# A change to a kernel

A Trainium2 kernel in raw Bass. Each change is traced through the code before it is run; then its result is given, and at the end why.

## The inputs

From the reference program:

~~~python
kernel_name = 'mk_recurrent_d1_jaxref_r4_8a5df0'
~~~

The reference program's inputs, by name, type and shape:

~~~text
L0_attn_hidden_states: float32 [8, 512, 512]
L0_attn_Wqkv_w: float32 [4096, 512]
L0_attn_Wqkv_b: float32 [4096]
L0_attn_lambda_q1: float32 [128]
L0_attn_lambda_k1: float32 [128]
L0_attn_lambda_q2: float32 [128]
L0_attn_lambda_k2: float32 [128]
L0_attn_subln_w: float32 [256]
L0_attn_out_w: float32 [512, 2048]
L0_attn_out_b: float32 [512]
L0_ffn_weight: float32 [512, 512]
L0_ffn_bias: float32 [512]
~~~

## The kernel

This version passes the check below. Parts that the changes do not touch are left out, as marked.

~~~python
import math
from contextlib import ExitStack
import concourse.bass as bass
from concourse import mybir
F32 = mybir.dt.float32
F16 = mybir.dt.float16
BF16 = mybir.dt.bfloat16
I32 = mybir.dt.int32
ALU = mybir.AluOpType
ACT = mybir.ActivationFunctionType
AX = mybir.AxisListType
MAX_REDUCE = bass.bass_isa.ReduceOp.max
P = 128
B, S, HID = 8, 512, 512
NT = S // P
NC = HID // P
G = 4
CH = 4096
D = 128
E = 2 * D
QC, KC, VC = 0, 16, 24
OC = 16
STEPS = 8
NS = G * STEPS
LAYER = 1
LAMBDA_INIT = 0.8 - 0.6 * math.exp(-0.3 * LAYER)
EPS = 1e-5
EXP_MASK = 0x7F800000
X_SCALE = 16.0
# ... lines 30 to 35 stand in the diff
    steps = [[] for _ in range(NS)]
    for g in (1, 2, 3):
        for s in range(STEPS):
            kind, j = PROJ[s]
            steps[(g - 1) * STEPS + s].append((kind, g, j))
# ... lines 41 to 48 stand in the diff
        steps[last + 1] += [("xT", 0, 2), ("xT", 0, 3)]
# ... lines 50 to 55 stand in the diff
FILLS_B = sum(map(len, schedule(True, True)))
assert len(PROLOGUE) % 2 == 0 and FILLS_0 % 2 == 0 and FILLS_B % 2 == 0
HI_B = sum(t[0] in ("q", "k", "xT") for s in schedule(True, True) for t in s)
HI_PRO = sum(t[0] in ("q", "k", "xT") for t in PROLOGUE)
class Part:
    def __init__(self, eng, b, has_prev=True, has_next=True):
        self.b, self.prev, self.next = b, has_prev, has_next
        looped = not isinstance(b, int)
        keep = eng.snap if looped else (lambda v: v)
        self.step0 = keep(b * NS)
        if looped:
            self.fill0 = keep(b * FILLS_B + (len(PROLOGUE) + FILLS_0 - FILLS_B))
        else:
            self.fill0 = len(PROLOGUE) + (FILLS_0 + (b - 1) * FILLS_B if b else 0)
        self.v0 = keep(b * 8 + 2)
        self.hi0 = keep(b * HI_B + HI_PRO)
        self.blk0 = keep(b * NT)
        self.steps = schedule(has_prev, has_next)
        self.order = [t for s in self.steps for t in s]
        self.first = [sum(map(len, self.steps[:s])) for s in range(NS)]
    def fill(self, kind, g, j):
        if kind in ("q", "k", "v") and g == 0 and self is not None:
            return self.fill0 + (PROJ.index((kind, j)) - len(PROJ))
        return self.fill0 + self.order.index((kind, g, j))
def build(nc, x_d, wqkv_d, bqkv_d, lq1_d, lk1_d, lq2_d, lk2_d, sub_d, ow_d, ob_d, fw_d, fb_d, out_d):
# ... lines 81 to 83 left out
    with ctx:
        def sb(name, shape, dt):
            return ctx.enter_context(nc.sbuf_tensor(name, shape, dt))
        def sem(name):
            return ctx.enter_context(nc.semaphore(name))
# ... lines 89 to 99 left out
        xin = sb("xin", [P, NT, HID], F32)
        aq = sb("aq", [P, NT, HID], BF16)
        aqT = sb("aqT", [P, NC, P], BF16)
        gate = sb("gate", [P, NT, HID], F32)
        t1 = sb("t1", [P, HID], F32)
        t2 = sb("t2", [P, HID], F32)
        pp = sb("pp", [P, 2, S], F32)
        pT = sb("pT", [P, 2, S], F16)
        on = sb("on", [P, 2, E], F32)
        junk = sb("junk", [P, E], BF16)
# ... lines 110 to 122 stand in the diff
        bgrp = sb("bgrp", [P, G, 8], F32)
        bound = sb("bound", [P, G, 8], F32)
        scl = sb("scl", [P, G, 8], F32)
        bsc = sb("bsc", [P, G, 8], F32)
        ssc = sb("ssc", [P, 16], F32)
# ... lines 128 to 133 left out
        apart = small[:, 40:41]
# ... lines 135 to 141 left out
        sumsq = sb("sumsq", [P, 1], F32)
        norm = sb("norm", [P, 4], F32)
        stats = sb("stats", [P, 6], F32)
        mv = sb("mv", [P, 2], F32)
        rstd = sb("rstd", [P, 2], F32)
        am = sb("am", [P, 2, 16], F32)
        ps = ctx.enter_context(nc.psum_tensor("ps", [P, 8, 512], F32))
        fbank = [ps[:, 0, :], ps[:, 1, :]]
        sc_ps = ps[:, 2:4, :]
        pT_ps = ps[:, 4, :]
        oT_ps = ps[:, 5, :]
        o_ps = [ps[:, 6, 0:E], ps[:, 7, 0:E]]
# ... lines 154 to 159 left out
        ld_x = sem("ld_x")
        ld_res = sem("ld_res")
        res_free = sem("res_free")
# ... lines 163 to 165 left out
        su_red = sem("su_red")
        su_scale = sem("su_scale")
        su_exp = sem("su_exp")
        su_bT = sem("su_bT")
        su_pe = sem("su_pe")
# ... lines 171 to 176 stand in the diff
        recip_done = sem("recip_done")
        coef_done = sem("coef_done")
        comb_done = sem("comb_done")
        pT_done = sem("pT_done")
        pT_hi = sem("pT_hi")
        pT_lo = sem("pT_lo")
        pv_done = sem("pv_done")
        sq_done = sem("sq_done")
# ... lines 185 to 191 left out
        oT_lo = sem("oT_lo")
        fill_done = sem("fill_done")
# ... lines 194 to 196 left out
        v_lo = sem("v_lo")
# ... lines 198 to 201 left out
        stat1 = sem("stat1")
        stat2 = sem("stat2")
        veps = sem("veps")
        rstd_done = sem("rstd_done")
        xn_done = sem("xn_done")
        q_link = sem("q_link")
        q_done = sem("q_done")
        block = ctx.enter_context(nc.Block())
        def wait(eng, s, value):
            if isinstance(value, int) and value <= 0:
                return
            eng.wait_ge(s, value)
        def slot(n):
            base = heads if n < 8 else qkv
# ... lines 216 to 231 left out
        def _(sp):
            sp.dma_start(bnat[0:32, :], bqkv_d.rearrange("(c p) -> c p", p=P)).then_inc(ld_small, 16)
            sp.dma_start(bnat[32:34, :], sub_d.rearrange("(c p) -> c p", p=P)).then_inc(ld_small, 16)
            def load_w(n):
                c = tile_chunk(n)
                sp.dma_start(slot(n), wqkv_d[c * P:(c + 2) * P, :].rearrange("(a p) h -> p a h", p=P))\
# ... lines 238 to 240 left out
            for n, v in enumerate((lq1_d, lk1_d, lq2_d, lk2_d)):
                sp.dma_start(pp[:, 0, n * D:(n + 1) * D], v.partition_broadcast(P)).then_inc(ld_lam, 16)
            sp.dma_start(vbias[:].rearrange("p g e -> p (g e)"),
                         bqkv_d[VC * P:CH].partition_broadcast(P)).then_inc(ld_bias, 16)
            sp.dma_start(obias[:], ob_d.partition_broadcast(P)).then_inc(ld_bias, 16)
            sp.dma_start(fbias[:], fb_d.partition_broadcast(P)).then_inc(ld_bias, 16)
            for n in range(4, 16):
                load_w(n)
            sp.dma_start(gate[:], fw_d.rearrange("(k p) h -> p k h", p=P)).then_inc(ld_fw, 16)
            sp.dma_start(xin[:], x_v[0]).then_inc(ld_x, 16)
            for n in range(8):
                sp.wait_ge(su_req, n // 4 + 2)
                sp.wait_ge(su_pe, 2 * (n + 1))
                nb, half = n // 2, n % 2
                sp.dma_start(slot(n), ow_d[nb * P:(nb + 1) * P, half * 1024:(half + 1) * 1024]
                             .rearrange("p (a n) -> p a n", a=2)).then_inc(ld_ow[n], 16)
            def store(part, k, blk0):
                sp.dma_start(xres[:], x_v[part, :, k, :]).then_inc(ld_res, 16)
                wait(sp, summed, blk0 + k + 1)
                sp.dma_start(out_v[part, :, k, :], res[:]).then_inc(res_free, 16)
            def body(part):
                if part.next:
                    wait(sp, fill_done, part.fill0 - len(PROJ))
                    wait(sp, q_done, part.blk0 + (NT + NT))
                    sp.dma_start(xin[:], x_v[part.b + 1]).then_inc(ld_x, 16)
                if part.prev:
                    for k in range(NT):
                        store(part.b - 1, k, part.blk0 - NT)
            batches(sp, body)
            for k in range(NT):
                store(B - 1, k, (B - 1) * NT)
            sp.wait_ge(res_free, 16 + 16 * B * NT)
        @block.tensor
        def _(pe):
            mm, tr = nc.tensor.matmul, nc.tensor.transpose
            def split3(out, pairs):
                n = len(pairs)
                for j, ((ah, al), (bh, bl)) in enumerate(pairs):
                    mm(out, ah, bh, start=j == 0, stop=False)
                    mm(out, ah, bl, start=False, stop=False)
                    last = mm(out, al, bh, start=False, stop=j == n - 1)
                return last
            def fill(part, kind, g, j, n, parity):
# ... lines 284 to 290 left out
                elif kind == "v":
# ... lines 292 to 298 left out
                elif kind == "xT":
                    for a in range(NC):
                        last = tr(bank[:, a * P:(a + 1) * P], xin[:, j, a * P:(a + 1) * P], ident[:])
                elif kind == "aT":
                    half = bank.bitcast(BF16)
                    for a in range(NC):
                        last = tr(half[:, a * P:(a + 1) * P], aq[:, j, a * P:(a + 1) * P], identb[:])
                elif kind == "ffn":
                    for a in range(NC):
                        last = mm(bank, aqT[:, a, :], wffn[:, a, :], start=a == 0, stop=a == NC - 1)
# ... lines 309 to 312 left out
                last.then_inc(fill_done, 1)
            def scores(g, s, step):
                i, h = s // 2, s % 2
                w = (i + 1) * P
                wait(pe, exp_done, step)
                for m in range(2):
                    q, k = qT[g % 2], kT[g % 2]
                    tok = slice(i * P, w)
                    out = sc_ps[:, m, 0:w]
# ... lines 322 to 328 stand in the diff
                h = s % 2
                wait(pe, on_done, step + 1)
                for e in range(2):
                    last = tr(oT_ps[:, (2 * h + e) * P:(2 * h + e + 1) * P], on[:, h, e * P:(e + 1) * P], ident[:])
                if h == 1:
                    last.then_inc(oT_done, 1)
            def attend(g, s, step):
                i = s // 2
                wait(pe, pT_hi, step + 1)
                wait(pe, pT_lo, step + 1)
                wait(pe, on_done, step - 1)
                v = vv[g % 2]
                split3(o_ps[s % 2], [((pT[:, 0, k * P:(k + 1) * P], pT[:, 1, k * P:(k + 1) * P]),
                                      (v[:, 0, k, :], v[:, 1, k, :])) for k in range(i + 1)])\
# ... lines 343 to 349 stand in the diff
                pe.wait_ge(ld_w[t], 16)
                for a in range(2):
                    wait(pe, su_free, n - 7)
                    for c in range(NC):
                        last = tr(ps[:, n % 8, c * P:(c + 1) * P], slot(t)[:, a, c * P:(c + 1) * P], ident[:])
                    last.then_inc(su_pe, 1)
                    n += 1
            for k in range(NT):
                pe.wait_ge(q_done, k + 1)
                wait(pe, su_free, n - 7)
                half = ps[:, n % 8, :].bitcast(BF16)
                for c in range(NC):
                    last = tr(half[:, c * P:(c + 1) * P], aq[:, k, c * P:(c + 1) * P], identb[:])
                last.then_inc(su_pe, 1)
                n += 1
            for t in range(8):
                pe.wait_ge(ld_ow[t], 16)
                for a in range(2):
                    wait(pe, su_free, n - 7)
                    for c in range(4):
                        last = tr(ps[:, n % 8, c * P:(c + 1) * P], slot(t)[:, a, c * P:(c + 1) * P], ident[:])
# ... lines 371 to 373 left out
            for n, (kind, g, j) in enumerate(PROLOGUE):
                if kind == "xT":
                    pe.wait_ge(xn_done, j + 1)
# ... lines 377 to 379 left out
            pe.wait_ge(fill_free, len(PROLOGUE) - 4)
            scores(0, 0, 0)
            def body(part):
                for s in range(NS):
                    g, r = s // STEPS, s % STEPS
                    step = part.step0 + s
                    if s + 1 < NS or part.next:
                        g1, r1 = (s + 1) // STEPS % G, (s + 1) % STEPS
                        if r1 < 2:
                            nxt = part.fill0 + (len(part.order) - len(PROJ)) if s + 1 == NS else \
                                part.fill("k", g1, 0)
                            if g1 == 0:
                                wait(pe, fill_free, nxt + (4 if r1 == 0 else 6))
                            else:
                                wait(pe, fill_free, part.fill("q", g1, 1 if r1 == 0 else 3) + 1)
                        scores(g1, r1, step + 1)
                    wait(pe, comb_done, step + 1)
                    for k in range(r // 2 + 1):
                        last = tr(pT_ps[:, k * P:(k + 1) * P], pp[:, 0, k * P:(k + 1) * P], ident[:])
                    last.then_inc(pT_done, 1)
                    for a, (kind, gg, j) in enumerate(part.steps[s]):
                        local = part.first[s] + a
                        if kind == "xT":
                            wait(pe, xn_done, part.blk0 + (NT + j + 1))
                        elif kind == "k" and gg == 0 and j == 0:
                            wait(pe, fill_free, part.fill0 + (part.order.index(("xT", 0, NT - 1)) + 1))
                        elif kind == "aT":
# ... lines 407 to 430 stand in the diff
            run = nc.scalar.activation
            act.wait_ge(su_req, 1)
            run(lamv[:, 2:4], lamv[:, 0:2], ACT.Exp).then_inc(su_exp, 1)
            n = 0
            hi = 0
            for t in range(16):
                g, kind = t // 4, t % 4
                act.wait_ge(su_scale, g + 1)
                for a in range(2):
                    act.wait_ge(su_pe, n + 1)
                    c = tile_chunk(t) + a
                    run(wqkv[:, 0, :, c * P:(c + 1) * P], ps[:, n % 8, :].rearrange("p (a n) -> p a n", a=NC),
                        ACT.Copy, scale=scl[:, g, 2 * kind + a:2 * kind + a + 1]).then_inc(su_hi, 1)
                    n += 1
            n += NT
            act.wait_ge(su_scale, G + 1)
            for t in range(8):
                nb, half = t // 2, t % 2
                for a in range(2):
                    act.wait_ge(su_pe, n + 1)
                    v = ps[:, n % 8, :].rearrange("p (c e n) -> p e c n", c=2, e=2)
                    c0 = half * 8 + a * 4
                    w = wout[:, 0, c0:c0 + 4, nb * P:(nb + 1) * P].rearrange("p (c e) n -> p e c n", e=2)
                    for e in range(2):
                        last = run(w[:, e], v[:, e], ACT.Copy, scale=subs[:, e:e + 1])
                    last.then_inc(su_hi, 1)
                    n += 1
            def fill(part, kind, g, j, n, parity, nhi, nv, blk):
                bank = fbank[parity]
                if kind in ("q", "k"):
                    act.wait_ge(fill_done, n + 1)
                    run(dst(kind, g, j, 0), bank, ACT.Identity, bias=bsc[:, g, scol(kind, g, j):scol(kind, g, j) + 1])\
                        .then_inc(fill_hi, 1)
                elif kind == "xT":
                    act.wait_ge(fill_done, n + 1)
                    run(xT[:, 0, :, j * P:(j + 1) * P], bank.rearrange("p (a n) -> p a n", a=NC),
                        ACT.Copy, scale=X_SCALE).then_inc(fill_hi, 1)
                elif kind == "v":
                    act.wait_ge(fill_free, n + 1)
                    run(vv[g % 2][:, 0, 2 * j:2 * j + 2, :], v32[:], ACT.Copy).then_inc(v_hi, 1)
                elif kind == "ffn":
                    act.wait_ge(fill_free, n + 1)
                    run(t2[:], t1[:], ACT.Tanh, scale=0.5).then_inc(tanh_done, 1)
            def exps(g, s, step):
                w = (s // 2 + 1) * P
                wait(act, ebias_done, step + 1)
                for m in range(2):
                    c = 4 * g + 2 * (s % 2) + m
                    last = run(pp[:, m, 0:w], sc_ps[:, m, 0:w], ACT.Exp, bias=ebias[:, m:m + 1],
                               scale=ssc[:, c:c + 1], accum_out=psum_l[:, s % 2, m:m + 1])
                last.then_inc(exp_done, 1)
            def normalised(s, step):
                wait(act, norm_done, step + 1)
                run(on[:, s % 2, :], o_ps[s % 2], ACT.Copy, scale=norm[:, 2:3]).then_inc(on_done, 1)
            def heads_hi(g, i, pair):
                wait(act, oT_done, pair + 1)
                run(oT[:, 0, 4 * g:4 * g + 4, i * P:(i + 1) * P], oT_ps.rearrange("p (c n) -> p c n", c=4), ACT.Copy)\
                    .then_inc(oT_hi, 1)
            for n, (kind, g, j) in enumerate(PROLOGUE):
                fill(None, kind, g, j, n, n % 2, 0, 0, 0)
            exps(0, 0, 0)
            def body(part):
                pair0 = part.step0 // 2 if isinstance(part.step0, int) else act.snap(part.b * (NS // 2))
                for s in range(NS):
                    g, r = s // STEPS, s % STEPS
                    step = part.step0 + s
                    if s or part.prev:
                        normalised((s - 1) % STEPS, step - 1)
                    w = (r // 2 + 1) * P
                    wait(act, pT_done, step + 1)
                    run(pT[:, 0, 0:w], pT_ps[:, 0:w], ACT.Copy, scale=sigma).then_inc(pT_hi, 1)
                    if s + 1 < NS or part.next:
                        exps((s + 1) // STEPS % G, (s + 1) % STEPS, step + 1)
# ... lines 504 to 514 stand in the diff
        @block.vector
        def _(dve):
            ts, tt, stt = nc.vector.tensor_scalar, nc.vector.tensor_tensor, nc.vector.scalar_tensor_tensor
            links = [0]
            def link(ins):
                links[0] += 1
                ins.then_inc(su_link, 1)
                dve.wait_ge(su_link, links[0])
            def power_scale(out, value, power):
# ... lines 524 to 545 stand in the diff
                last = nc.vector.tensor_copy(bgrp[:, :, col:col + c1 // G],
                                             bT[:, c0:c0 + c1].rearrange("p (g c) -> p g c", g=G))
            link(last)
            link(stt(out=babs[:], in0=bgrp[:], scalar=-1.0, in1=bgrp[:], op0=ALU.mult, op1=ALU.max))
            def scan(g):
                for t in range(4 * g, 4 * g + 4):
                    dve.wait_ge(ld_w[t], 16)
                    last = nc.vector.tensor_reduce(out=amax[:, g, 2 * (t % 4):2 * (t % 4) + 2], in_=slot(t),
                                                   axis=AX.X, op=ALU.max, apply_absolute_value=True)
                link(last)
                stt(out=bound[:, g, :], in0=amax[:, g, :], scalar=float(HID), in1=babs[:, g, :],
                    op0=ALU.mult, op1=ALU.add).then_inc(su_req, 1)
            def scales(g):
                dve.wait_ge(su_red, g + 1)
                v6, v7 = amax[:, g, 6:7], amax[:, g, 7:8]
                link(tt(v6, v6, v7, ALU.max))
                link(nc.vector.tensor_copy(v7, v6))
                power_scale(scl[:, g, :], amax[:, g, :], 10)
                ts(bsc[:, g, :], bgrp[:, g, :], X_SCALE, None, ALU.mult)
                for m in range(4):
                    last = tt(ssc[:, 4 * g + m:4 * g + m + 1], scl[:, g, 2 + m:3 + m],
                              scl[:, g, m % 2:m % 2 + 1], ALU.mult)
                link(last)
                tt(bsc[:, g, :], bsc[:, g, :], scl[:, g, :], ALU.mult).then_inc(su_scale, 1)
            def low(t, n):
                g, kind = t // 4, t % 4
                for a in range(2):
                    dve.wait_ge(su_hi, n + a + 1)
                    c = tile_chunk(t) + a
                    stt(out=wqkv[:, 1, :, c * P:(c + 1) * P], in0=ps[:, (n + a) % 8, :].rearrange("p (a n) -> p a n", a=NC),
                        scalar=scl[:, g, 2 * kind + a:2 * kind + a + 1], in1=wqkv[:, 0, :, c * P:(c + 1) * P],
                        op0=ALU.mult, op1=ALU.subtract).then_inc(su_free, 1)
            dve.wait_ge(ld_lam, 64)
            for m in range(2):
                last = tt(pp[:, 1, m * D:(m + 1) * D], pp[:, 0, 2 * m * D:(2 * m + 1) * D],
                          pp[:, 0, (2 * m + 1) * D:(2 * m + 2) * D], ALU.mult)
            link(last)
            nc.vector.tensor_reduce(out=lamv[:, 0:2], in_=pp[:, 1, 0:2 * D].rearrange("p (m d) -> p m d", m=2),
                                    axis=AX.X, op=ALU.add).then_inc(su_req, 1)
            scan(0)
            for g in range(G):
                scales(g)
                if g + 1 < G:
                    scan(g + 1)
# ... lines 590 to 597 stand in the diff
                nc.vector.tensor_copy(wffn[:, :, k * P:(k + 1) * P],
                                      ps[:, n % 8, :].bitcast(BF16)[:, 0:512].rearrange("p (a n) -> p a n", a=NC))\
                    .then_inc(su_free, 1)
            for t in range(8):
                dve.wait_ge(ld_ow[t], 16)
                last = nc.vector.tensor_reduce(out=oamax[:, t:t + 1], in_=slot(t), axis=AX.XY, op=ALU.max,
                                               apply_absolute_value=True)
            link(last)
            nc.vector.tensor_reduce(out=otmp[:, 1:2], in_=bT[:, 32:34], axis=AX.X, op=ALU.max, apply_absolute_value=True)
            nc.vector.tensor_reduce(out=otmp[:, 0:1], in_=oamax[:, 0:8], axis=AX.X, op=ALU.max).then_inc(su_req, 1)
            dve.wait_ge(su_red, G + 1)
            link(tt(otmp[:, 4:5], otmp[:, 2:3], otmp[:, 3:4], ALU.mult))
            power_scale(otmp[:, 5:6], otmp[:, 4:5], 14)
            link(nc.vector.reciprocal(otmp[:, 6:7], otmp[:, 5:6]))
            ts(cout, otmp[:, 6:7], 0.5 / ON_SCALE, None, ALU.mult)
            ts(subs, bT[:, 32:34], otmp[:, 5:6], 1.0 - LAMBDA_INIT, ALU.mult, ALU.mult).then_inc(su_scale, 1)
            dve.wait_ge(su_exp, 1)
            link(tt(lamv[:, 4:5], lamv[:, 2:3], lamv[:, 3:4], ALU.subtract))
            link(ts(lamv[:, 5:6], lamv[:, 4:5], LAMBDA_INIT, None, ALU.add))
            link(ts(neglam, lamv[:, 5:6], -1.0, None, ALU.mult))
            link(tt(lamv[:, 6:7], lamv[:, 5:6], neglam, ALU.max))
            link(ts(lamv[:, 7:8], lamv[:, 6:7], float(S), 1.0, ALU.mult, ALU.add))
            power_scale(sigma, lamv[:, 7:8], 14)
            link(ts(eg, scl[:, :, 6], sigma, None, ALU.mult))
            link(tt(eg, eg, eg, ALU.mult))
            link(ts(eg, eg, EPS * (X_SCALE / ON_SCALE) ** 2, None, ALU.mult))
            link(nc.vector.reciprocal(ssc[:], ssc[:]))
            link(ts(ssc[:], ssc[:], float(D) ** -0.5 / X_SCALE ** 2, None, ALU.mult))
            dve.wait_ge(ld_bias, 48)
            ts(obias[:], obias[:], 0.5, None, ALU.mult)
            for g in range(G):
                last = ts(vbias[:, g, :], vbias[:, g, :], scl[:, g, 6:7], X_SCALE, ALU.mult, ALU.mult)
# ... lines 630 to 632 left out
            for t in range(8):
                nb, half = t // 2, t % 2
                for a in range(2):
                    n = 36 + 2 * t + a
                    dve.wait_ge(su_hi, n - NT + 1)
                    v = ps[:, n % 8, :].rearrange("p (c e n) -> p e c n", c=2, e=2)
                    c0 = half * 8 + a * 4
                    w = [wout[:, part, c0:c0 + 4, nb * P:(nb + 1) * P].rearrange("p (c e) n -> p e c n", e=2)
                         for part in range(2)]
                    for e in range(2):
# ... lines 643 to 660 stand in the diff
                    dve.wait_ge(fill_hi, nhi + 1)
                    c = scol(kind, g, j)
                    stt(out=dst(kind, g, j, 1), in0=bank, scalar=bsc[:, g, c:c + 1], in1=dst(kind, g, j, 0),
                        op0=ALU.add, op1=ALU.subtract).then_inc(fill_free, 1)
                elif kind == "xT":
                    dve.wait_ge(fill_hi, nhi + 1)
                    tok = slice(j * P, (j + 1) * P)
                    stt(out=xT[:, 1, :, tok], in0=bank.rearrange("p (a n) -> p a n", a=NC), scalar=X_SCALE,
                        in1=xT[:, 0, :, tok], op0=ALU.mult, op1=ALU.subtract).then_inc(fill_free, 1)
                elif kind == "v":
                    dve.wait_ge(fill_done, n + 1)
                    wait(dve, v_lo, nv)
                    tt(v32[:], bank.rearrange("p (a e) -> p a e", a=2),
                       vbias[:, g, :].unsqueeze(1).broadcast_to([P, 2, E]), ALU.add).then_inc(fill_free, 1)
                elif kind == "aT":
                    dve.wait_ge(fill_done, n + 1)
                    nc.vector.tensor_copy(aqT[:].rearrange("p a n -> p (a n)"), bank.bitcast(BF16)[:, 0:HID])\
                        .then_inc(fill_free, 1)
                elif kind == "ffn":
                    dve.wait_ge(fill_done, n + 1)
                    tt(t1[:], bank, fbias[:], ALU.add).then_inc(fill_free, 1)
                else:
                    dve.wait_ge(fill_done, n + 1)
                    wait(dve, res_free, nout)
                    stt(out=res[:], in0=bank, scalar=cout, in1=obias[:], op0=ALU.mult, op1=ALU.add)\
                        .then_inc(fill_free, 1)
            def gating(k, part):
                wait(dve, tanh_done, part.blk0 + (k + 1))
                if part.prev:
                    wait(dve, gated, part.blk0)
                stt(out=gate[:, k, :], in0=t2[:], scalar=1.0, in1=t1[:], op0=ALU.add, op1=ALU.mult)\
                    .then_inc(gate_done, 1)
            def maxima(g, s, step):
# ... lines 694 to 699 stand in the diff
                tt(ebias[:], negmax[:], ssc[:, c:c + 2], ALU.mult).then_inc(ebias_done, 1)
            def combine(s, step):
                w = (s // 2 + 1) * P
                l = psum_l[:, s % 2, :]
                wait(dve, exp_done, step + 1)
                nc.vector.reciprocal(coef[:, 0:1], l[:, 1:2]).then_inc(recip_done, 1)
                wait(dve, recip_done, step + 1)
                ts(coef[:, 1:2], l[:, 0:1], coef[:, 0:1], neglam, ALU.mult, ALU.mult).then_inc(coef_done, 1)
                wait(dve, coef_done, step + 1)
                stt(out=pp[:, 0, 0:w], in0=pp[:, 1, 0:w], scalar=coef[:, 1:2], in1=pp[:, 0, 0:w],
                    op0=ALU.mult, op1=ALU.add).then_inc(comb_done, 1)
            def heads_lo(g, i, pair):
                wait(dve, oT_hi, pair + 1)
                tok = slice(i * P, (i + 1) * P)
                tt(oT[:, 1, 4 * g:4 * g + 4, tok], oT_ps.rearrange("p (c n) -> p c n", c=4),
# ... lines 715 to 722 stand in the diff
                nhi += kind != "v"
            maxima(0, 0, 0)
            combine(0, 0)
# ... lines 726 to 732 stand in the diff
                    g, r = s // STEPS, s % STEPS
                    step = part.step0 + s
                    more = s + 1 < NS or part.next
                    if more:
                        maxima((s + 1) // STEPS % G, (s + 1) % STEPS, step + 1)
                    w = (r // 2 + 1) * P
# ... lines 739 to 783 stand in the diff
                pool.wait_ge(su_req, g + 2)
                nc.gpsimd.partition_all_reduce(amax[:, g, :], bound[:, g, :], P, MAX_REDUCE).then_inc(su_red, 1)
            pool.wait_ge(su_req, G + 2)
            nc.gpsimd.partition_all_reduce(otmp[:, 2:4], otmp[:, 0:2], P, MAX_REDUCE).then_inc(su_red, 1)
            def root(n):
                wait(pool, stat2, n + 1)
                pt(rstd[:, 0:1], mv[:, 1:2], eps, ALU.add).then_inc(veps, 1)
                wait(pool, veps, n + 1)
                pt(rstd[:, 1:2], rstd[:, 0:1], minushalf, ALU.pow).then_inc(rstd_done, 1)
            for k in range(NT):
                root(k)
            def v_low(g, j, nv):
                pool.wait_ge(v_hi, nv + 1)
                pt(vv[g % 2][:, 1, 2 * j:2 * j + 2, :], v32[:], vv[g % 2][:, 0, 2 * j:2 * j + 2, :],
                   ALU.subtract).then_inc(v_lo, 1)
            for j in range(2):
                v_low(0, j, j)
            def finish(k, n, free):
                wait(pool, fill_free, free)
                wait(pool, gate_done, n + 1)
                pt(res[:], res[:], gate[:, k, :], ALU.mult).then_inc(gated, 1)
                wait(pool, gated, n + 1)
                wait(pool, ld_res, (n + 1) * 16)
                pt(res[:], res[:], xres[:], ALU.add).then_inc(summed, 1)
            def body(part):
                nv = 0
                for s in range(NS):
                    g, r = s // STEPS, s % STEPS
                    step = part.step0 + s
                    for a, (kind, gg, j) in enumerate(part.steps[s]):
                        if kind == "v":
                            v_low(gg, j, part.v0 + nv)
# ... lines 816 to 823 stand in the diff
                    wait(pool, l2_done, step + 1)
                    pt(norm[:, 3:4], norm[:, 0:1], eg[:, g:g + 1], ALU.mult).then_inc(eps_done, 1)
                    wait(pool, eps_done, step + 1)
                    wait(pool, sq_done, step + 1)
                    pt(norm[:, 1:2], norm[:, 3:4], sumsq[:, 0:1], ALU.add).then_inc(var_done, 1)
# ... lines 829 to 836 stand in the diff
        "L0_ffn_weight", "L0_ffn_bias"]
def kernel(**inputs):
    import numpy as _np
    import concourse.bacc as _bacc
# ... lines 841 to 844 left out
    for name in _INS:
        a = _np.ascontiguousarray(inputs[name])
        arrays[f"in_{name}"] = a
        args.append(nc.dram_tensor(f"in_{name}", a.shape, _mybir.dt.from_np(a.dtype), kind="ExternalInput").ap())
    args.append(nc.dram_tensor("out_x", (B, S, HID), F32, kind="ExternalOutput").ap())
# ... lines 850 to 852 left out
~~~

## The check

Each version is built for the chip and then run in the instruction-level simulator with its race detector on. The run must end, and the outputs must be finite and agree with the reference within bounds. A version can fail by a data race, a semaphore race, a deadlock, NaN or inf, wrong values, a read of memory that it has not written, or a refusal by the build. The simulator fills memory that was never written with NaN and refuses most reads of bytes that still belong to an earlier tile. The race detector takes semaphore waits and drains, with what follows from them, as order. Queue order serves between TensorE's matmuls and transposes, except in the row-tile case below; on another engine it does not order a compute instruction's write after an earlier compute instruction's read, whatever the distance. It also counts as data races, when nothing orders them, two engines on one PSUM bank and 32-partition quadrant, reads included; two matmuls from different row tiles of one tiling mode into one bank and quadrant; and two Pool instructions in which different Q7 cores both read or both write the same 16 partitions, the cores being counted from each operand's start partition. A wait on an engine's compute instruction covers its earlier compute instructions. Most reads of SBUF or PSUM bytes last written under another tensor's name are refused, padding included.

## Change 1, to the kernel above

~~~diff
--- before.py
+++ after.py
@@ -30,6 +30,9 @@
 ON_SCALE = 2.0 ** 11
 SQ_SCALE = 2.0 ** -4 / ON_SCALE
 MASKED = -2.0 ** 126
+QUANT = 8
+PREP = 3 + QUANT
+PREP_STEPS = range(10, 24)
 ROUND = 0.75 * 2.0 ** 23
 PROJ = [("k", 0), ("k", 1), ("q", 0), ("q", 1), ("q", 2), ("q", 3), ("v", 0), ("v", 1)]
 def schedule(has_prev, has_next):
@@ -41,8 +44,10 @@
     for k in range(NT):
         if has_prev:
             steps[2 * k + 1].append(("out", 0, k))
-        steps[STEPS + 2 * k].append(("aT", 0, k))
-        steps[STEPS + 2 * k + 1].append(("ffn", 0, k))
+        a = (STEPS + 2 * k) if has_next else 3 * STEPS + (0, 1, 2, 4)[k]
+        f = (STEPS + 2 * k + 1) if has_next else 3 * STEPS + (1, 2, 4, 6)[k]
+        steps[a].append(("aT", 0, k))
+        steps[f].insert(0, ("ffn", 0, k))
     if has_next:
         last = 3 * STEPS
         steps[last] += [("xT", 0, 0), ("xT", 0, 1)]
@@ -50,6 +55,9 @@
         at = [2, 2, 3, 4, 5, 6, 6, 7]
         for s, (kind, j) in zip(at, PROJ):
             steps[last + s].append((kind, 0, j))
+    else:
+        for k in range(NT - 1):
+            steps[3 * STEPS + 2 * k + 3].append(("last", 0, k))
     return steps
 PROLOGUE = [("xT", 0, k) for k in range(NT)] + [(kind, 0, j) for kind, j in PROJ]
 FILLS_0 = sum(map(len, schedule(False, True)))
@@ -110,13 +118,14 @@
         v32 = sb("v32", [P, 2, E], F32)
         res = sb("res", [P, HID], F32)
         xres = sb("xres", [P, HID], F32)
+        q1, q2 = res, xres
         ident = sb("ident", [P, P], F32)
         identb = sb("identb", [P, P], BF16)
-        maskb = sb("maskb", [P, P], BF16)
+        mask = sb("mask", [P, P], F32)
         vbias = sb("vbias", [P, G, E], F32)
         obias = sb("obias", [P, HID], F32)
         fbias = sb("fbias", [P, HID], F32)
-        bnat = sb("bnat", [34, P], F32)
+        bnat = t1[0:34, 0:P]
         bT = sb("bT", [P, 34], F32)
         amax = sb("amax", [P, G, 8], F32)
         babs = sb("babs", [P, G, 8], F32)
@@ -171,6 +180,7 @@
         su_hi = sem("su_hi")
         su_free = sem("su_free")
         scores_done = sem("scores_done")
+        mask_done = sem("mask_done")
         max_done = sem("max_done")
         ebias_done = sem("ebias_done")
         exp_done = sem("exp_done")
@@ -322,7 +332,6 @@
                     qh, ql = q[:, 0, 2 * h + m, tok], q[:, 1, 2 * h + m, tok]
                     mm(out, qh, k[:, 0, m, 0:w], start=True, stop=False)
                     mm(out, qh, k[:, 1, m, 0:w], start=False, stop=False)
-                    mm(sc_ps[:, m, i * P:w], identb[:], maskb[:], start=False, stop=False)
                     last = mm(out, ql, k[:, 0, m, 0:w], start=False, stop=True)
                 last.then_inc(scores_done, 1)
             def transpose_o(s, step):
@@ -343,7 +352,7 @@
                     .then_inc(pv_done, 1)
             pe.wait_ge(consts, 6)
             pe.wait_ge(ld_small, 32)
-            tr(ps[:, 7, 0:34], bnat[:, :], ident[0:34, 0:34]).then_inc(su_bT, 1)
+            tr(ps[:, 7, 0:34], bnat, ident[0:34, 0:34]).then_inc(su_bT, 1)
             pe.wait_ge(su_link, 1)
             n = 0
             for t in range(16):
@@ -407,24 +416,26 @@
                             wait(pe, q_done, part.blk0 + (NT + j + 1))
                         elif kind == "ffn":
                             wait(pe, fill_free, part.fill("aT", 0, j) + 1)
+                        elif kind == "last":
+                            wait(pe, oT_lo, part.pair0 + (G - 1) * NT + j + 1)
                         elif kind == "out":
                             wait(pe, oT_lo, part.pair0 - (NT - j - 1))
                         fill(part, kind, gg, j, part.fill0 + local, local % 2)
+                    if r in (0, 4):
+                        wait(pe, v_lo, part.v0 + (2 * g - 2 + (1 if r == 0 else 2)))
+                    attend(g, r, step)
                     if s or part.prev:
                         if r % 2 == 1:
                             wait(pe, oT_lo, part.pair0 + (s - 1) // 2)
                         transpose_o((s - 1) % STEPS, step - 1)
-                    if r in (0, 4):
-                        wait(pe, v_lo, part.v0 + (2 * g - 2 + (1 if r == 0 else 2)))
-                    attend(g, r, step)
             def with_pairs(part):
                 part.pair0 = part.step0 // 2 if isinstance(part.step0, int) else pe.snap(part.b * (NS // 2))
                 body(part)
             batches(pe, with_pairs)
             transpose_o(STEPS - 1, B * NS - 1)
-            for k in range(NT):
+            for k in range(NT - 1, NT):
                 wait(pe, oT_lo, (B - 1) * (NS // 2) + (G - 1) * NT + k + 1)
-                n = len(PROLOGUE) + FILLS_0 + (B - 2) * FILLS_B + len(sum(schedule(True, False), [])) + k
+                n = len(PROLOGUE) + FILLS_0 + (B - 2) * FILLS_B + len(sum(schedule(True, False), []))
                 fill(None, "out", 0, k, n, n % 2)
         @block.scalar
         def _(act):
@@ -504,11 +515,11 @@
                     for a, (kind, gg, j) in enumerate(part.steps[s]):
                         local = part.first[s] + a
                         fill(part, kind, gg, j, part.fill0 + local, local % 2, 0, 0, 0)
+                    wait(act, pv_done, step + 1)
+                    run(junk[:], o_ps[r % 2], ACT.Square, scale=SQ_SCALE, accum_out=sumsq[:, 0:1]).then_inc(sq_done, 1)
                     if (s or part.prev) and s % 2 == 0:
                         before = (s - 1) % NS
                         heads_hi(before // STEPS, before % STEPS // 2, pair0 + (s // 2 - 1))
-                    wait(act, pv_done, step + 1)
-                    run(junk[:], o_ps[r % 2], ACT.Square, scale=SQ_SCALE, accum_out=sumsq[:, 0:1]).then_inc(sq_done, 1)
             batches(act, body)
             normalised(STEPS - 1, B * NS - 1)
             heads_hi(G - 1, NT - 1, B * NS // 2 - 1)
@@ -524,22 +535,32 @@
                 link(ts(value, value, 2.0 ** -30, None, ALU.max))
                 link(ts(value.bitcast(I32), value.bitcast(I32), EXP_MASK, None, ALU.bitwise_and))
                 link(ts(out.bitcast(I32), value.bitcast(I32), -1.0, float((254 + power) << 23), ALU.mult, ALU.add))
-            def quantise(src, out, n):
-                base = n * 6 if isinstance(n, int) else n
-                blk = lambda v: v.rearrange("p (a n) -> p a n", n=32)
+            def quantise(op, src, out, base):
+                def blk(v):
+                    return v.rearrange("p (a n) -> p a n", n=32)
                 pw = am[:, 1, :].unsqueeze(2).broadcast_to([P, 16, 32])
-                def chained(ins, k):
-                    ins.then_inc(q_link, 1)
-                    wait(dve, q_link, base + k)
-                ts(t1[:].bitcast(I32), src.bitcast(I32), EXP_MASK, None, ALU.bitwise_and)
-                chained(nc.vector.tensor_reduce(out=am[:, 0, :], in_=blk(src), axis=AX.X, op=ALU.max,
-                                                apply_absolute_value=True), 1)
-                chained(ts(am[:, 1, :].bitcast(I32), am[:, 0, :].bitcast(I32), EXP_MASK, None, ALU.bitwise_and), 2)
-                chained(stt(out=blk(t1[:]), in0=pw, scalar=0.25, in1=blk(t1[:]), op0=ALU.mult, op1=ALU.max), 3)
-                chained(stt(out=t2[:], in0=t1[:], scalar=ROUND, in1=src, op0=ALU.mult, op1=ALU.add), 4)
-                chained(stt(out=t2[:], in0=t1[:], scalar=-ROUND, in1=t2[:], op0=ALU.mult, op1=ALU.add), 5)
-                chained(stt(out=blk(t2[:]), in0=pw, scalar=1.5, in1=blk(t2[:]), op0=ALU.mult, op1=ALU.min), 6)
-                stt(out=blk(out), in0=pw, scalar=-1.5, in1=blk(t2[:]), op0=ALU.mult, op1=ALU.max).then_inc(q_done, 1)
+                if op:
+                    wait(dve, q_link, base + op)
+                if op == 0:
+                    ins = ts(q1[:].bitcast(I32), src.bitcast(I32), EXP_MASK, None, ALU.bitwise_and)
+                elif op == 1:
+                    ins = nc.vector.tensor_reduce(out=am[:, 0, :], in_=blk(src), axis=AX.X, op=ALU.max,
+                                                  apply_absolute_value=True)
+                elif op == 2:
+                    ins = ts(am[:, 1, :].bitcast(I32), am[:, 0, :].bitcast(I32), EXP_MASK, None, ALU.bitwise_and)
+                elif op == 3:
+                    ins = stt(out=blk(q1[:]), in0=pw, scalar=0.25, in1=blk(q1[:]), op0=ALU.mult, op1=ALU.max)
+                elif op == 4:
+                    ins = stt(out=q2[:], in0=q1[:], scalar=ROUND, in1=src, op0=ALU.mult, op1=ALU.add)
+                elif op == 5:
+                    ins = stt(out=q2[:], in0=q1[:], scalar=-ROUND, in1=q2[:], op0=ALU.mult, op1=ALU.add)
+                elif op == 6:
+                    ins = stt(out=blk(q2[:]), in0=pw, scalar=1.5, in1=blk(q2[:]), op0=ALU.mult, op1=ALU.min)
+                else:
+                    ins = stt(out=blk(out), in0=pw, scalar=-1.5, in1=blk(q2[:]), op0=ALU.mult, op1=ALU.max)
+                    ins.then_inc(q_done, 1)
+                    return
+                ins.then_inc(q_link, 1)
             dve.wait_ge(su_bT, 1)
             link(nc.vector.tensor_copy(bT[:], ps[:, 7, 0:34]))
             for c0, c1, col in ((KC, 8, 0), (QC, 16, 2), (VC, 8, 6)):
@@ -590,8 +611,10 @@
                 for t in range(4 * g, 4 * g + 4):
                     low(t, 2 * t)
             dve.wait_ge(ld_fw, 16)
+            dve.wait_ge(res_free, 16)
             for k in range(NT):
-                quantise(gate[:, k, :], aq[:, k, :], k)
+                for op in range(QUANT):
+                    quantise(op, gate[:, k, :], aq[:, k, :], k * (QUANT - 1))
             for k in range(NT):
                 n = 32 + k
                 dve.wait_ge(su_pe, n + 1)
@@ -643,18 +666,24 @@
                         last = stt(out=w[1][:, e], in0=v[:, e], scalar=subs[:, e:e + 1], in1=w[0][:, e],
                                    op0=ALU.mult, op1=ALU.subtract)
                     last.then_inc(su_free, 1)
-            def statistics(k, n, loaded):
-                if k == 0:
-                    wait(dve, ld_x, loaded)
-                nc.vector.bn_stats(stats[:], xin[:, k, :]).then_inc(stat1, 1)
-                wait(dve, stat1, n + 1)
-                nc.vector.memset(apart, 0.0)
-                nc.vector.bn_aggr(mv[:], stats[:]).then_inc(stat2, 1)
-            def normalise(k, n, qbase):
-                wait(dve, rstd_done, n + 1)
-                ts(xin[:, k, :], xin[:, k, :], mv[:, 0:1], rstd[:, 1:2], ALU.subtract, ALU.mult).then_inc(xn_done, 1)
-                wait(dve, xn_done, n + 1)
-                quantise(xin[:, k, :], aq[:, k, :], qbase)
+            def prepare(k, op, n, loaded, base):
+                if op == 0:
+                    if k == 0:
+                        wait(dve, ld_x, loaded)
+                    nc.vector.bn_stats(stats[:], xin[:, k, :]).then_inc(stat1, 1)
+                elif op == 1:
+                    wait(dve, stat1, n + 1)
+                    nc.vector.memset(apart, 0.0)
+                    nc.vector.bn_aggr(mv[:], stats[:]).then_inc(stat2, 1)
+                elif op == 2:
+                    wait(dve, rstd_done, n + 1)
+                    ts(xin[:, k, :], xin[:, k, :], mv[:, 0:1], rstd[:, 1:2], ALU.subtract, ALU.mult).then_inc(xn_done, 1)
+                else:
+                    if op == 3:
+                        wait(dve, xn_done, n + 1)
+                        if k == 0:
+                            wait(dve, res_free, 16 * (n - NT + 1))
+                    quantise(op - 3, xin[:, k, :], aq[:, k, :], base)
             def fill(kind, g, j, n, parity, nhi, nv, nout):
                 bank = fbank[parity]
                 if kind in ("q", "k"):
@@ -694,6 +723,9 @@
                 w = (s // 2 + 1) * P
                 c = 4 * g + 2 * (s % 2)
                 wait(dve, scores_done, step + 1)
+                diag = sc_ps[:, :, w - P:w]
+                tt(diag, diag, mask[:].unsqueeze(1).broadcast_to([P, 2, P]), ALU.add).then_inc(mask_done, 1)
+                wait(dve, mask_done, step + 1)
                 nc.vector.tensor_reduce(out=negmax[:], in_=sc_ps[:, :, 0:w], axis=AX.X, op=ALU.max, negate=True)\
                     .then_inc(max_done, 1)
                 wait(dve, max_done, step + 1)
@@ -715,8 +747,8 @@
                    oT[:, 0, 4 * g:4 * g + 4, tok], ALU.subtract).then_inc(oT_lo, 1)
             dve.wait_ge(su_pe, 36)
             for k in range(NT):
-                statistics(k, k, 16)
-                normalise(k, k, NT + k)
+                for op in range(PREP):
+                    prepare(k, op, k, 16, (NT + k) * (QUANT - 1))
             nhi = 0
             for n, (kind, g, j) in enumerate(PROLOGUE):
                 fill(kind, g, j, n, n % 2, nhi, j, 0)
@@ -726,7 +758,18 @@
             def body(part):
                 looped = not isinstance(part.b, int)
                 pair0 = dve.snap(part.b * (NS // 2)) if looped else part.b * (NS // 2)
-                quant0 = dve.snap(part.b * (6 * NT) + 12 * NT) if looped else None
+                ql = QUANT - 1
+                quant0 = dve.snap(part.b * (ql * NT) + 2 * ql * NT) if looped else (part.b + 2) * ql * NT
+                preps = [0]
+                def prepare_some(s, slot):
+                    if not part.next or s not in PREP_STEPS:
+                        return
+                    slots = 3 * len(PREP_STEPS)
+                    until = (3 * (s - PREP_STEPS[0]) + slot + 1) * PREP * NT // slots
+                    while preps[0] < until:
+                        k, op = divmod(preps[0], PREP)
+                        prepare(k, op, part.blk0 + (NT + k), (part.b + 2) * 16, quant0 + ql * k)
+                        preps[0] += 1
                 nhi = nv = 0
                 gates = []
                 for s in range(NS):
@@ -739,45 +782,41 @@
                     wait(dve, pT_hi, step + 1)
                     stt(out=pT[:, 1, 0:w], in0=pT_ps[:, 0:w], scalar=sigma, in1=pT[:, 0, 0:w],
                         op0=ALU.mult, op1=ALU.subtract).then_inc(pT_lo, 1)
+                    if s % 2 == 1 and (s > 2 or part.prev):
+                        before = (s - 3) % NS
+                        heads_lo(before // STEPS, before % STEPS // 2, pair0 + ((s - 1) // 2 - 1))
+                    prepare_some(s, 0)
                     if more:
                         combine((s + 1) % STEPS, step + 1)
+                    prepare_some(s, 1)
                     for k in gates:
                         gating(k, part)
                     gates = []
                     for a, (kind, gg, j) in enumerate(part.steps[s]):
                         local = part.first[s] + a
-                        nout = part.b * (16 * NT) + 16 * (j - NT + 1)
+                        nout = part.b * (16 * NT) + 16 * (j + 1 - (0 if kind == "last" else NT))
                         fill(kind, gg, j, part.fill0 + local, local % 2, part.hi0 + nhi,
                              part.v0 + nv, nout)
                         nhi += kind in ("q", "k", "xT")
                         nv += kind == "v"
                         if kind == "ffn":
                             gates.append(j)
-                    if (s or part.prev) and s % 2 == 0:
-                        before = (s - 1) % NS
-                        heads_lo(before // STEPS, before % STEPS // 2, pair0 + (s // 2 - 1))
-                    if part.next and g == 2:
-                        k = r // 2
-                        if r % 2 == 0:
-                            statistics(k, part.blk0 + (NT + k), (part.b + 2) * 16)
-                        else:
-                            normalise(k, part.blk0 + (NT + k),
-                                      quant0 + 6 * k if looped else part.b * NT + 2 * NT + k)
+                    prepare_some(s, 2)
             batches(dve, body)
             heads_lo(G - 1, NT - 1, B * NS // 2 - 1)
-            for k in range(NT):
-                n = len(PROLOGUE) + FILLS_0 + (B - 2) * FILLS_B + len(sum(schedule(True, False), [])) + k
+            for k in range(NT - 1, NT):
+                n = len(PROLOGUE) + FILLS_0 + (B - 2) * FILLS_B + len(sum(schedule(True, False), []))
                 fill("out", 0, k, n, n % 2, 0, 0, 16 * ((B - 1) * NT + k + 1))
         @block.gpsimd
         def _(pool):
             pt = nc.gpsimd.tensor_tensor
-            for m in (ident, identb, maskb):
+            for m in (ident, identb, mask):
                 nc.gpsimd.memset(m[:], 0.0).then_inc(consts, 1)
             pool.wait_ge(consts, 3)
             for m in (ident, identb):
                 nc.gpsimd.affine_select(out=m[:], in_=m[:], compare_op=ALU.not_equal, fill=1.0, base=0,
                                         pattern=[[-1, P]], channel_multiplier=1).then_inc(consts, 1)
-            nc.gpsimd.affine_select(out=maskb[:], in_=maskb[:], compare_op=ALU.is_ge, fill=MASKED, base=0,
+            nc.gpsimd.affine_select(out=mask[:], in_=mask[:], compare_op=ALU.is_ge, fill=MASKED, base=0,
                                     pattern=[[-1, P]], channel_multiplier=1).then_inc(consts, 1)
             nc.gpsimd.memset(res[:], 0.0).then_inc(res_free, 16)
             for g in range(G):
@@ -816,8 +855,12 @@
                             nv += 1
                         elif kind == "out":
                             finish(j, part.blk0 + (j - NT), part.fill0 + (part.first[s] + a + 1))
-                    if part.next and g == 2 and r % 2 == 0:
-                        root(part.blk0 + (NT + r // 2))
+                        elif kind == "last":
+                            finish(j, part.blk0 + j, part.fill0 + (part.first[s] + a + 1))
+                    for k in range(NT):
+                        at = 3 * PREP_STEPS[0] + ((PREP * k + 2) * 3 * len(PREP_STEPS) - 1) // (PREP * NT)
+                        if part.next and at // 3 == s:
+                            root(part.blk0 + (NT + k))
                     wait(pool, exp_done, step + 1)
                     l1 = psum_l[:, r % 2, 0:1]
                     pt(norm[:, 0:1], l1, l1, ALU.mult).then_inc(l2_done, 1)
@@ -829,8 +872,8 @@
                     wait(pool, var_done, step + 1)
                     pt(norm[:, 2:3], norm[:, 1:2], minushalf, ALU.pow).then_inc(norm_done, 1)
             batches(pool, body)
-            for k in range(NT):
-                n = len(PROLOGUE) + FILLS_0 + (B - 2) * FILLS_B + len(sum(schedule(True, False), [])) + k
+            for k in range(NT - 1, NT):
+                n = len(PROLOGUE) + FILLS_0 + (B - 2) * FILLS_B + len(sum(schedule(True, False), []))
                 finish(k, (B - 1) * NT + k, n + 1)
 _INS = ["L0_attn_hidden_states", "L0_attn_Wqkv_w", "L0_attn_Wqkv_b", "L0_attn_lambda_q1", "L0_attn_lambda_k1",
         "L0_attn_lambda_q2", "L0_attn_lambda_k2", "L0_attn_subln_w", "L0_attn_out_w", "L0_attn_out_b",
~~~

### Trace

1. The diff in order.
- Constants `QUANT = 8`, `PREP = 11`, `PREP_STEPS = 10..23`. `schedule` moves aT/ffn in the last block to steps 24 to 30, and adds `"last"` fills.
- `q1, q2 = res, xres`; `maskb` becomes F32 `mask`; `bnat` becomes a view of `t1`; new semaphore `mask_done`.
- PE: the mask matmul goes; `attend` is moved ahead of `transpose_o`; `"last"` waits on `oT_lo`; the tail is cut to k = 3.
- ACT: Square is moved ahead of `heads_hi`.
- DVE: `quantise` is split into eight ops on `q1`/`q2`; `prepare` replaces statistics/normalise; a mask add is made in `sc_ps` banks 2 and 3; `heads_lo` moves to odd steps; `prepare_some` runs in three slots.
- Pool: `mask` is built; `finish` also serves `"last"`; `root` moves.
- The SP queue is not in the diff.

2. `bnat = t1[0:34, 0:P]`. Its bytes are written by the two `ld_small` DMAs, and PE waits `ld_small, 32` before the transpose. Does anything else write `t1` earlier? The setup `quantise` now uses `res`/`xres`, so the first other writer printed is the ffn fill, after DVE passed `su_bT`, which follows the PE read. No clash.

3. Mask add: `tt(diag, diag, mask...broadcast)` on VectorE has one PSUM input and one SBUF input, output fp32, which is a legal form. It waits `scores_done, step + 1`, and `tensor_reduce` waits `mask_done, step + 1`. ACT reads `sc_ps` only after `ebias_done`, and PE rewrites it only after `exp_done`. For s = 0, w = 128 and the diagonal is 0:128; for r = 7, w = 512 and it is 384:512. `mask` is produced by Pool, and PE's `consts, 6` precedes all scores. Ordered.

4. `heads_lo`: at s = 3, `before = 0`, pair 0; at s = 1 with prev, `before = 30`, pair0 − 1; at s = 31, pair0 + 14. ACT makes pair 0 at the end of s = 2, earlier than DVE's s = 3. PE at s = 3 waits `oT_lo` 1 for its `transpose_o(2)`; DVE's `heads_lo` at s = 3 needs `oT_hi` 1, from ACT's s = 2, and of PE's step 3 nothing later than `pT_done`, already issued by PE. Does this loop back? At s = 2 ACT's Square waits `pv_done` from `attend(2)`, which PE issues before `transpose_o(1)`; ACT then waits `oT_done`. No cycle.

5. `"last"` fills: j = 0 at step 27 needs `oT_lo` pair0 + 13, and DVE's `heads_lo` at s = 27 gives pair index 12, so count 13, ahead of its fills. j = 2 at step 31 needs 15, given at s = 31. The gate for k = 0 comes from ffn at step 25, gated at 26. For k = 2, ffn is at 28 and gating at 29, before 31. The chains close.

6. `q1 = res`. Setup waits `res_free, 16`, which is Pool's memset. In a body, op 3 for k = 0 waits `res_free, 16 * (n - NT + 1)`. For b = 0, n = 4, value 16. For b = 6, n = 28, value 400 = 16 + 16·24, meaning all stores of blocks 0 to 5 have landed. So `res` is free of its reader. DVE's own later "out" fill overwrites `res` after waits that follow the quantise chain.

7. `q2 = xres`. Who else writes `xres`? SP: `sp.dma_start(xres[:], x_v[part, :, k, :]).then_inc(ld_res, 16)`, the first line of `store`, issued before any wait of its own. Within a block, load k + 1 follows `summed` for k, so Pool's read is finished. What holds the first load of a body behind the previous body's quantisation?

8. For a body with `part.next`, SP runs `wait(sp, q_done, part.blk0 + (NT + NT))`. `q_done` gets 4 from the setup gate, 4 from block 0, then 4 per body. For b = 1 the value is 12, reached once body 0 has prepared block 1. So the load of x block 0 into `xres` follows that preparation. For b = 6 the value is 32: block 6 prepared in body 5. Closed for b = 1 to 6.

9. For b = 7, `part.next` is false. The whole `if part.next:` group, with the `q_done` wait, is skipped, and SP goes to `store(6, 0, 24)`, starting at once with the load of `xres`. The queue before it: body 6 ends with `store(5, 3, 20)`, which waits `summed` ≥ 24, starts the store from `res`, and moves on. `summed` 24 comes from `finish` of the out fill at step 7 of body 6. So the DMA into `xres` for block 6 is issued around step 7 or 8 of body 6.

10. Body 6 has `part.next`, so DVE prepares block 7 in steps 10 to 23, and ops 4 to 6 of `quantise` write and read `q2`, which is `xres`. Is there a wait between the two? DVE's op 3 waits `res_free` 400, i.e. the 24th store. That store is issued just before the `xres` load; the load signals only `ld_res`, on which DVE has no printed wait. The Trainium skill's DMA page says two DMAs through one engine are not ordered in completion, so the store's semaphore says nothing of the load. In the other direction SP has no `q_done` wait here.

11. Could the unseen `batches` add one? Printed values fix the last part: `FILLS_0 + (B - 2) * FILLS_B + len(sum(schedule(True, False), []))` puts block 7 as a part without next, and its SP body is printed in full. In the earlier version `xres` had no DVE user, so the early load was harmless there.

12. The values suffer as well. If the load lands first, rows of x[6, 0] are overwritten by quantiser scratch, and `finish` for block 6, k = 0 adds that scratch, since its `ld_res` count of 25·16 is already met. Otherwise the load may clobber `q2` in mid-chain.

13. Weighing: setup use of `xres` is safe because the first load of it comes in body 1. The unordered pair is a DMA write of `xres` and DVE writes and reads of the same bytes in body 6, present on every schedule. Wrong output would follow later, at block 6's residual add. The forecast is a data race on `xres`, reported ahead of any value comparison.

Verdict before the run: it fails with a data race (chance of passing: 4 in 100).

### Result

The version deadlocked.

~~~text
DeadlockException: Deadlock detected!
simulate(): machine quiescent with 25 timeline(s) still parked — deadlock:
  core 0 I-10945: parked on SemWait { wait: SyncWait { sync_type: semaphore, id: 162, ant_name: Some("fill_done"), wait_mode: sem_ge_reg, wait_value: None, wait_reg: Some("SP_tmp_111") }, receive_overhead_ns: 0 }
  core 0 I-1283: parked on SemWait { wait: SyncWait { sync_type: semaphore, id: 164, ant_name: Some("fill_free"), wait_mode: sem_ge_imm, wait_value: Some(34), wait_reg: None }, receive_overhead_ns: 12 }
  core 0 I-5804: parked on SemWait { wait: SyncWait { sync_type: semaphore, id: 164, ant_name: Some("fill_free"), wait_mode: sem_ge_imm, wait_value: Some(33), wait_reg: None }, receive_overhead_ns: 8 }
[cut]
~~~

## Trying a fix

The cut message gives fill_free targets 34 and 33. In block 0, fill 32 is v0 of step 14 and 33 is aT 3: ACT's "v" branch waits 33, PE's ffn 3 waits 34. VectorE has not freed fill 32. Its step 14 runs prepare k=1 op 1 in slot 0 and op 2 in slot 1, which waits rstd_done before the fills. Pool's `at` for k=1 is 42, also step 14, but `root` stands behind `v_low`, which needs v_hi, hence fill_free 33: a cycle, set off by prepare_some(s, 1). Root must precede that step's fills; that keeps the slots. Also mended: steps 9 and 10 (xres, q_done), and ffn 1 rewriting t1 at step 26 with no wait after gating(0) read it.

~~~diff
--- before.py
+++ after.py
@@ -272,5 +272,6 @@
                 if part.next:
                     wait(sp, fill_done, part.fill0 - len(PROJ))
-                    wait(sp, q_done, part.blk0 + (NT + NT))
+                wait(sp, q_done, part.blk0 + (NT + NT))
+                if part.next:
                     sp.dma_start(xin[:], x_v[part.b + 1]).then_inc(ld_x, 16)
                 if part.prev:
@@ -796,4 +797,6 @@
                         local = part.first[s] + a
                         nout = part.b * (16 * NT) + 16 * (j + 1 - (0 if kind == "last" else NT))
+                        if kind == "ffn":
+                            wait(dve, gate_done, part.blk0 + j)
                         fill(kind, gg, j, part.fill0 + local, local % 2, part.hi0 + nhi,
                              part.v0 + nv, nout)
@@ -850,4 +853,8 @@
                     g, r = s // STEPS, s % STEPS
                     step = part.step0 + s
+                    for k in range(NT):
+                        at = 3 * PREP_STEPS[0] + ((PREP * k + 2) * 3 * len(PREP_STEPS) - 1) // (PREP * NT)
+                        if part.next and at // 3 == s:
+                            root(part.blk0 + (NT + k))
                     for a, (kind, gg, j) in enumerate(part.steps[s]):
                         if kind == "v":
@@ -858,8 +865,4 @@
                         elif kind == "last":
                             finish(j, part.blk0 + j, part.fill0 + (part.first[s] + a + 1))
-                    for k in range(NT):
-                        at = 3 * PREP_STEPS[0] + ((PREP * k + 2) * 3 * len(PREP_STEPS) - 1) // (PREP * NT)
-                        if part.next and at // 3 == s:
-                            root(part.blk0 + (NT + k))
                     wait(pool, exp_done, step + 1)
                     l1 = psum_l[:, r % 2, 0:1]
~~~

Roots fall in steps 10, 14, 17 and 21. Their stat2 comes from VectorE work that needs nothing of Pool in the same step, so root can go first and v_low follows. SP's last body waits q_done 36, reached after body 6's preparation: 8 + 4 * 7. The gate_done count blk0 + j is what gating has already given, so it cannot block. The left-out lines and another hidden race remain the main risk. Chance of passing: 77 in 100.

The patched version passed the check.

The run confirms that moving `root` ahead of the fills cures the deadlock; the patched version was not run on a chip. The `q_done` and `gate_done` waits were not tested alone. In the last block SP's first `xres` load gives up its overlap with body 6's preparation. In the other blocks the `gate_done` wait adds nothing, since `maxima` waits `max_done` between gating and the next ffn fill.

## Why change 1 failed

Each engine runs its queue in order, so a wait must not stand ahead of work in its own queue that it depends on through other engines. Before the change, `statistics` and Pool's `root` stood at an even step of g = 2 and `normalise` at the next, each after its step's fills, so the answer never stood behind a later fill. These are real semaphore waits, so a chip would hang too (not run). The unordered use of `xres` is a hazard on a chip too, since no wait orders SP's DMA against VectorE's accesses to the same bytes. For `t1` the check's rule decides: on VectorE, queue order does not order a write after an earlier read, so that write needs a wait that covers the read. Whether a chip would meet a fault on `t1` was not shown.

The trace in hindsight. No step visited `prepare_some` against Pool's `root`. Step 1 lists "`root` moves" and "`prepare_some` runs in three slots", but neither was run with numbers. It was assumed without checking that Pool reaches `root` before DVE needs `rstd_done`.

Step 4's "No cycle" covered only `heads_lo`, Square and the PE transposes. Step 5 followed the gating of the last block for `"last"` but not the rewriting of `t1` beside it. Step 13 put the `xres` race first, yet that lies in body 6, while this stop comes in body 0.

The counts of steps 6 and 8 (400, 12, 32) hold. The race of steps 9 to 12 follows from the printed lines, but no run reached it unpatched. The patched version does not have it: `wait(sp, q_done, ...)` there stands outside `if part.next`, and for b = 7 its value is 36, all preparations done.

To carry over. When work is respread over finer slots on one engine and another engine must answer in mid-chain, compute for every item the slot of the request, the answer and the wait. Then check that nothing the answering engine waits for before its answer depends, directly or through other engines, on work that stands behind that wait in the asking engine's queue.
